# A change to a kernel

A Trainium2 kernel in raw Bass. Each change is traced through the code before it is run; then its result is given, and at the end why.

## The inputs

From the reference program:

~~~python
kernel_name = 'mk_decoder_preln_d1_seqx_r4_e64f81'
~~~

The reference program's inputs, by name, type and shape:

~~~text
x: float32 [8, 256, 512]
ctx_2048: float32 [8, 256, 512]
L0_attn_Wq: float32 [512, 512]
L0_attn_Wk: float32 [512, 128]
L0_attn_Wv: float32 [512, 128]
L0_attn_Wo: float32 [512, 512]
L0_xattn_ssm_kernel: float32 [32, 512]
L0_xattn_D: float32 [32]
L0_ffn_w_gate: float32 [2048, 512]
L0_ffn_w_up: float32 [2048, 512]
L0_ffn_w_down: float32 [512, 2048]
L0_ffn_subln_weight: float32 [2048]
~~~

## The kernel

This version passes the check below. Parts that the changes do not touch are left out, as marked.

~~~python
from contextlib import ExitStack
import concourse.bass as bass
from concourse import mybir
ALU = mybir.AluOpType
ACT = mybir.ActivationFunctionType
AX = mybir.AxisListType
BF16 = mybir.dt.bfloat16
F32 = mybir.dt.float32
F32R = mybir.dt.float32r
I32 = mybir.dt.int32
P = 128
B, T, C = 8, 256, 512
TT = T // P
CK = C // P
HKV, G, DH = 4, 4, 32
# ... lines 16 to 18 left out
L = C
LB = L // P
PAIRS = HD * (HD + 1) // 2
WIDE = 64
# ... lines 23 to 26 left out
FF = 2048
NT = B * TT
WCH = 12
PIECES = WCH * FF // C
LN_EPS, RMS_EPS, SUB_EPS, Q_EPS = 1e-5, 1.1920929e-07, 1e-6, 1e-5
RSQRT_GUESS = float(0x5F3759DF)
MAGIC = 12582912.0
class Signal:
    def __init__(self, sem, per):
        self.sem, self.per = sem, per
    def at(self, turn, n):
        return turn * self.per + n
def wait(eng, signal, turn, n):
# ... lines 40 to 45 stand in the diff
    def sb(name, shape, dt=F32):
        return ctx.enter_context(nc.sbuf_tensor(name, shape, dt))
    def sig(name, per=1):
        return Signal(ctx.enter_context(nc.semaphore(name)), per)
    NH = NV + TT * HQ
    wq_s, wv_s, wo_s = sb("wq_s", [P, CK, C]), sb("wv_s", [P, CK, P]), sb("wo_s", [P, CK, C])
# ... lines 52 to 55 left out
    xn, xt = sb("xn", [P, TT, C]), sb("xt", [P, CK, T])
    xn2 = sb("xn2", [P, TT, C])
# ... lines 58 to 60 left out
    qn, vn = sb("qn", [P, TT, C]), sb("vn", [P, TT, P])
# ... lines 62 to 68 left out
    osq = sb("osq", [P, C])
# ... lines 70 to 73 left out
    SB, MB, OB, TB = m.ps[:, 0:2, :], m.ps[:, 2:4, :], m.ps[:, 4:6, :], m.ps[:, 6:8, :]
    d_wv, d_wq, d_wo, d_x0, d_x1, d_x = (sig(n) for n in ("d_wv", "d_wq", "d_wo", "d_x0", "d_x1", "d_x"))
    d_k, d_kp = sig("d_k"), sig("d_kp")
    d_qx = [sig(f"d_qx{kv}", 4 * 16) for kv in range(HKV)]
    c_ident, c_half, c_ones, c_pad, c_kp = (sig(n) for n in ("c_ident", "c_half", "c_ones", "c_pad", "c_kp"))
    s_bn1, s_mv1, s_ve1, s_rs1, s_xn = sig("s_bn1", 2), sig("s_mv1", 2), sig("s_ve1"), sig("s_rs1"), sig("s_xn", 2)
    s_xt, s_xte, s_q, s_v = sig("s_xt", 2), sig("s_xte", 2), sig("s_q", 2), sig("s_v")
    s_sq, s_vn, s_khi, s_klo = sig("s_sq", 3), sig("s_vn"), sig("s_khi"), sig("s_klo")
    s_ssq, s_ve2, s_nr, s_qn, s_ks = sig("s_ssq", 2), sig("s_ve2"), sig("s_nr", 11), sig("s_qn", 2), sig("s_ks")
    s_qt, s_qhi, s_qlo, s_kt, s_kx = sig("s_qt", 2), sig("s_qhi", 2), sig("s_qlo", 2), sig("s_kt", 2), sig("s_kx", 2)
    s_sc, s_e, s_vo, s_den, s_pv = sig("s_sc", 16), sig("s_e", 16), sig("s_vo"), sig("s_den", 2), sig("s_pv", 2)
    s_rd, s_y, s_wo = sig("s_rd", 2), sig("s_y", 2), sig("s_wo", 2)
    s_sso, s_ve3, s_ro, s_x1 = sig("s_sso", 2), sig("s_ve3"), sig("s_ro"), sig("s_x1", 2)
    s_bn2, s_mv2, s_ve4, s_rs4, s_xn2 = sig("s_bn2", 2), sig("s_mv2", 2), sig("s_ve4"), sig("s_rs4"), sig("s_xn2", 2)
    s_q2t, s_q2e = sig("s_q2t", 2), sig("s_q2e", 2)
    d_ws = [sig("d_ws0"), sig("d_ws1")]
    s_abs = sig("s_abs", 2)
    c_sum, c_tot, c_mean, c_scale = (sig(n) for n in ("c_sum", "c_tot", "c_mean", "c_scale"))
# ... lines 92 to 95 left out
    def _(sp):
# ... lines 97 to 118 left out
        for r in range(2):
            sp.dma_start(wst[:, r, :].rearrange("p (b n) -> p b n", n=C),
                         wall[r * 4:(r + 1) * 4].rearrange("b p n -> p b n")).then_inc(d_ws[r].sem, 16)
        spread_q(1)
        with sp.Fori(2, B - 1) as i:
            spread_q(i)
            for r in range(2):
                wait(sp, s_abs, i - 2, r + 1)
                sp.dma_start(wst[:, r, :].rearrange("p (b n) -> p b n", n=C),
                             wall[bass.ds((i - 1) * 8 + r * 4, 4)].rearrange("b p n -> p b n")
                             ).then_inc(d_ws[r].sem, 16)
        spread_q(B - 1)
# ... lines 131 to 139 left out
    def _(pe):
        def x_transpose(i, t):
            wait(pe, s_xn, i, t + 1)
            for k in range(CK):
                mm = pe.transpose(TB[:, t, k * P:(k + 1) * P], xn[:, t, k * P:(k + 1) * P], m.ident[:])
            mm.then_inc(s_xt.sem, 1)
        def v(i, t):
            wait(pe, s_xte, i, t + 1)
            for k in range(CK):
                mm = pe.matmul(TB[:, 0, t * P:(t + 1) * P], xt[:, k, t * P:(t + 1) * P], wv_s[:, k, :],
                               start=(k == 0), stop=(k == CK - 1))
            if t == TT - 1:
                mm.then_inc(s_v.sem, 1)
        def q(i, t, k, bank=MB):
            mm = pe.matmul(bank[:, t, :], xt[:, k, t * P:(t + 1) * P], wq_s[:, k, :],
                           start=(k == 0), stop=(k == CK - 1))
            if k == CK - 1:
                mm.then_inc(s_q.sem, 1)
        def qk_transpose(i, after=True):
            wait(pe, s_klo, i, 1)
            for t in range(TT):
                wait(pe, s_qn, i, t + 1)
                if after:
                    wait(pe, s_q2e, i - 2, t + 1)
                for k in range(CK):
                    mm = pe.transpose(TB[:, t, k * P:(k + 1) * P], qn[:, t, k * P:(k + 1) * P], m.ident[:])
                mm.then_inc(s_qt.sem, 1)
            for kv in range(HKV):
                for t in range(TT):
                    mm = pe.transpose(MB[:, kv // 2, (kv % 2 * TT + t) * P:(kv % 2 * TT + t + 1) * P],
                                      kparts[:, t * HKV + kv, :, :, :].rearrange("p a b d -> p (a b d)"), m.ident[:])
                if kv % 2 == 1:
                    mm.then_inc(s_kt.sem, 1)
        def scores(i, n):
# ... lines 174 to 180 left out
            pe.matmul(SB[:, n % 2, :], kx[:, kv, s * P:(s + 1) * P].bitcast(F32R),
                      qx[:, kv, gp * C:(gp + 1) * C].bitcast(F32R), start=True, stop=True).then_inc(s_sc.sem, 1)
        def q2_transpose(i, t, has_next=True):
# ... lines 184 to 186 left out
            for k in range(CK):
                mm = pe.transpose(TB[:, t, k * P:(k + 1) * P], xn2[:, t, k * P:(k + 1) * P], m.ident[:])
            mm.then_inc(s_q2t.sem, 1)
        def sum_weights(i):
            for gp in range(2):
                for s in range(TT):
                    for kv in range(HKV):
                        if s == 0 and kv == 0:
                            wait(pe, s_e, i, 15 + gp)
                        mm = pe.matmul(SB[kv * DH:(kv + 1) * DH, gp, :], m.ones[:, 0:DH],
                                       pt[:, s, kv, gp * C:(gp + 1) * C], start=(s == 0), stop=(s == TT - 1))
                mm.then_inc(s_den.sem, 1)
        def sum_values(i):
            wait(pe, s_vo, i, 1)
            for gp in range(2):
                for s in range(TT):
                    for kv in range(HKV):
                        mm = pe.matmul(OB[kv * DH:(kv + 1) * DH, gp, :], vo[:, s, kv * DH:(kv + 1) * DH],
                                       pt[:, s, kv, gp * C:(gp + 1) * C], start=(s == 0), stop=(s == TT - 1))
                mm.then_inc(s_pv.sem, 1)
        def project(i, first):
            if first:
                pe.wait_ge(d_wo.sem, 16)
            for t in range(TT):
                for k in range(CK):
                    if t == 0 and k % 2 == 0:
                        wait(pe, s_y, i, k // 2 + 1)
                    mm = pe.matmul(OB[:, t, :], yt[:, k, t * P:(t + 1) * P], wo_s[:, k, :],
                                   start=(k == 0), stop=(k == CK - 1))
                mm.then_inc(s_wo.sem, 1)
        def turn(i, has_prev=True, has_next=True):
            makes_next = has_prev and has_next
            scores(i, 0)
            scores(i, 1)
            for t in range(TT):
                if makes_next:
                    x_transpose(i + 1, t)
                scores(i, 2 + t)
            for t in range(TT):
                if makes_next:
                    v(i + 1, t)
                scores(i, 4 + t)
            for n in range(TT * CK):
                if makes_next:
                    q(i + 1, n // CK, n % CK)
                scores(i, 6 + n)
            for t in range(TT):
                scores(i, 14 + t)
            sum_weights(i)
            for t in range(TT):
                if has_prev:
                    q2_transpose(i - 1, t, has_next)
            if not has_prev:
                wait(pe, s_qn, i + 1, 2)
            sum_values(i)
            if has_next:
                qk_transpose(i + 1, after=has_prev)
            else:
                pe.wait_ge(c_sum.sem, 1)
                pe.matmul(MB[:, 0, 0:3], m.ones[:], wsum[:], start=True, stop=True).then_inc(c_tot.sem, 1)
            project(i, not has_prev)
# ... lines 248 to 260 left out
        for k in range(CK):
            q(1, 0, k, bank=OB)
        qk_transpose(0, after=False)
        for k in range(CK):
            q(1, 1, k, bank=OB)
# ... lines 266 to 268 left out
        turn(0, has_prev=False)
        with pe.Fori(1, B - 2) as i:
            turn(i)
        turn(B - 2)
        turn(B - 1, has_next=False)
# ... lines 274 to 277 left out
        for t in range(TT):
            wait(pe, s_q2e, B - 2, t + 1)
            q2_transpose(B - 1, t, has_next=False)
    @block.scalar
    def _(act):
        def x_out(i, t):
            wait(act, s_xt, i, t + 1)
            act.copy(xt[:, :, t * P:(t + 1) * P], TB[:, t, :].rearrange("p (k t) -> p k t", k=CK)
                     ).then_inc(s_xte.sem, 1)
        def v_out(i, first=False):
# ... lines 288 to 290 left out
            act.copy(kparts[:, :, 0, :, :].bitcast(F32R),
                     v.rearrange("p (n d) -> p n d", d=DH)[:, :, None, :].broadcast_to([P, NV, 2, DH])
                     ).then_inc(s_khi.sem, 1)
            if not first:
                wait(act, s_vo, i - 1, 1)
            act.copy(vn.rearrange("p t n -> p (t n)"), v).then_inc(s_vn.sem, 1)
        def q_square(i, t, bank=MB):
            wait(act, s_q, i, t + 1)
            act.activation(sq[:, TT * P + t * C:TT * P + (t + 1) * C], bank[:, t, :], ACT.Square
                           ).then_inc(s_sq.sem, 1)
        def qk_out(i):
            for t in range(TT):
                wait(act, s_qt, i, t + 1)
                act.copy(qpart[0].rearrange("p (g t) -> p g t", g=G)[:, :, t * P:(t + 1) * P].bitcast(F32R),
                         TB[:, t, :].rearrange("p (k t) -> p k t", k=CK)).then_inc(s_qhi.sem, 1)
            for h in range(2):
                wait(act, s_kt, i, h + 1)
                act.copy(kx[:, 2 * h:2 * h + 2, :].rearrange("p k t -> p (k t)").bitcast(F32R), MB[:, h, :]
                         ).then_inc(s_kx.sem, 1)
        def exponential(i, n):
# ... lines 311 to 315 left out
            act.activation(pt[:, s, kv, gp * C:(gp + 1) * C], SB[:, n % 2, :],
                           ACT.Exp, scale=kscale[:, c:c + 1]).then_inc(s_e.sem, 1)
        def q2_out(i, t):
            wait(act, s_q2t, i, t + 1)
            act.copy(m.qo.rearrange("p l b n -> p l (b n)")[:, :, bass.ds(i * T + t * P, P)],
# ... lines 321 to 335 left out
        def turn(i, has_prev=True, has_next=True):
            makes_next = has_prev and has_next
            exponential(i, 0)
            exponential(i, 1)
            for t in range(TT):
                if makes_next:
                    x_out(i + 1, t)
                exponential(i, 2 + t)
            exponential(i, 4)
            if makes_next:
                v_out(i + 1)
            for n in range(5, 10):
                exponential(i, n)
            if makes_next:
                q_square(i + 1, 0)
            for n in range(10, 13):
                exponential(i, n)
            if makes_next:
                q_square(i + 1, 1)
            for n in range(13, 16):
                exponential(i, n)
            for t in range(TT):
                if has_prev:
                    q2_out(i - 1, t)
            if has_next:
                if has_prev:
                    weight_sums(i)
                qk_out(i + 1)
            project(i, has_prev)
        for t in range(TT):
            x_out(0, t)
        v_out(0, first=True)
# ... lines 368 to 374 left out
        for t in range(TT):
            q_square(1, t, bank=OB)
        turn(0, has_prev=False)
        with act.Fori(1, B - 2) as i:
# ... lines 379 to 384 left out
    def _(dve):
        def row(i, t):
            return m.x[:, bass.ds(t * B + i, 1), :].rearrange("p o c -> p (o c)")
        def layer_norm_stats(i, stats, mv, ve, bn, agg, var):
# ... lines 389 to 396 left out
            nc.vector.tensor_scalar(ve[:], mv[:, :, 1], LN_EPS, None, ALU.add).then_inc(var.sem, 1)
        def rows_in(i, first=False):
            layer_norm_stats(i, stats, mv, ve1, s_bn1, s_mv1, s_ve1)
            wait(dve, s_rs1, i, 1)
            for t in range(TT):
                if not first:
                    wait(dve, s_xt, i - 1, t + 1)
                nc.vector.tensor_scalar(xn[:, t, :], row(i, t), mv[:, t, 0:1], rs1[:, t:t + 1],
                                        ALU.subtract, ALU.mult).then_inc(s_xn.sem, 1)
# ... lines 406 to 412 left out
        def qk_norms(i):
            for part, (lo, hi) in enumerate(((0, NV + HQ), (NV + HQ, NH))):
                wait(dve, s_sq, i, part + 2)
                nc.vector.tensor_reduce(ssq[:, lo:hi], sq[:, lo * DH:hi * DH].rearrange("p (n d) -> p n d", d=DH),
                                        AX.X, ALU.add).then_inc(s_ssq.sem, 1)
            wait(dve, s_ssq, i, 2)
            nc.vector.tensor_scalar(ve2[:], ssq[:], 1.0 / DH, RMS_EPS, ALU.mult, ALU.add).then_inc(s_ve2.sem, 1)
# ... lines 420 to 423 left out
            nc.vector.tensor_scalar(rqk[:].bitcast(I32), nt[:].bitcast(I32), -1.0, RSQRT_GUESS, ALU.mult, ALU.add
                                    ).then_inc(s_nr.sem, 1)
            for k in range(3):
                wait(dve, s_nr, i, 3 * k + 2)
                nc.vector.tensor_tensor(nt[:], rqk[:], rqk[:], ALU.mult).then_inc(s_nr.sem, 1)
                wait(dve, s_nr, i, 3 * k + 3)
                nc.vector.scalar_tensor_tensor(nt[:], nt[:], -0.5, ve2[:], ALU.mult, ALU.mult).then_inc(s_nr.sem, 1)
                wait(dve, s_nr, i, 3 * k + 4)
                nc.vector.scalar_tensor_tensor(rqk[:], nt[:], 1.5, rqk[:], ALU.add, ALU.mult).then_inc(s_nr.sem, 1)
        def q_normalise(i, bank=MB):
            wait(dve, s_nr, i, 11)
            for t in range(TT):
                nc.vector.tensor_tensor(qn[:, t, :].rearrange("p (h d) -> p h d", d=DH),
                                        bank[:, t, :].rearrange("p (h d) -> p h d", d=DH),
                                        spread(rqk[:, NV + t * HQ:NV + (t + 1) * HQ], DH), ALU.mult
                                        ).then_inc(s_qn.sem, 1)
        def k_scales(i, first=False):
            if not first:
                wait(dve, s_e, i - 1, 16)
            nc.vector.tensor_scalar(kscale[:], rqk[:, 0:NV], 1.0, None, ALU.mult).then_inc(s_ks.sem, 1)
# ... lines 444 to 451 left out
        def invert_sums(i, gp):
            wait(dve, s_den, i, gp + 1)
            nc.vector.reciprocal(y[:, gp * C:(gp + 1) * C], SB[:, gp, :]).then_inc(s_rd.sem, 1)
        def outputs(i, gp):
            wait(dve, s_pv, i, gp + 1)
            wait(dve, s_rd, i, gp + 1)
            nc.vector.tensor_tensor(y[:, gp * C:(gp + 1) * C], OB[:, gp, :], y[:, gp * C:(gp + 1) * C], ALU.mult
                                    ).then_inc(s_y.sem, 1)
        def residual(i):
            wait(dve, s_sso, i, 2)
            nc.vector.tensor_scalar(ve3[:], sso[:], 1.0 / C, RMS_EPS, ALU.mult, ALU.add).then_inc(s_ve3.sem, 1)
            wait(dve, s_ro, i, 1)
            for t in range(TT):
                nc.vector.scalar_tensor_tensor(row(i, t), OB[:, t, :], ro[:, t:t + 1], row(i, t),
                                               ALU.mult, ALU.add).then_inc(s_x1.sem, 1)
# ... lines 467 to 469 left out
            for t in range(TT):
                nc.vector.tensor_scalar(xn2[:, t, :], row(i, t), mv2[:, t, 0:1], rs4[:, t:t + 1],
                                        ALU.subtract, ALU.mult).then_inc(s_xn2.sem, 1)
        def weight_sums():
            dve.wait_ge(s_abs.sem, WCH)
            nc.vector.tensor_reduce(wsum[:], m.wabs.rearrange("p (w k) -> p w k", w=3), AX.X, ALU.add
                                    ).then_inc(c_sum.sem, 1)
        def weight_means():
            dve.wait_ge(c_tot.sem, 1)
            nc.vector.tensor_scalar(m.wmean[:], MB[:, 0, 0:3], 1.0 / (FF * C), Q_EPS, ALU.mult, ALU.max
# ... lines 480 to 484 left out
        def turn(i, has_prev=True, has_next=True, rows=True):
            if has_next:
                k_low(i + 1)
                if rows:
                    rows_in(i + 2)
                qk_norms(i + 1)
                if not has_prev:
                    q_normalise(i + 1, bank=OB)
            else:
                weight_sums()
            invert_sums(i, 0)
            if has_next:
                if has_prev:
                    q_normalise(i + 1)
                k_scales(i + 1)
            outputs(i, 0)
            invert_sums(i, 1)
            outputs(i, 1)
            if has_next:
                q_low(i + 1)
            else:
                weight_means()
            residual(i)
        nc.vector.memset(half[:], -0.5).then_inc(c_half.sem, 1)
        nc.vector.memset(m.ones[:], 1.0).then_inc(c_ones.sem, 1)
        nc.vector.memset(m.magic[:, 0:1], MAGIC).then_inc(c_ones.sem, 1)
        nc.vector.memset(m.magic[:, 1:2], -MAGIC).then_inc(c_ones.sem, 1)
# ... lines 512 to 514 left out
        rows_in(0, first=True)
# ... lines 516 to 520 left out
        k_scales(0, first=True)
# ... lines 522 to 524 left out
        nc.vector.tensor_tensor(kp[:, P - 1:P], kp[:, P - 1:P], dk[:], ALU.add).then_inc(c_kp.sem, 1)
        turn(0, has_prev=False)
        with dve.Fori(1, B - 2) as i:
            turn(i)
        turn(B - 2, rows=False)
        turn(B - 1, has_next=False)
    @block.gpsimd
    def _(pool):
# ... lines 533 to 535 left out
        def values(i, first=False):
            wait(pool, s_vn, i, 1)
            if not first:
                wait(pool, s_pv, i - 1, 2)
            apart(pool)
            nc.gpsimd.tensor_copy(vo[:], vn[:]).then_inc(s_vo.sem, 1)
        def turn(i, has_next=True, rows=True):
            if rows:
                power(rs1, ve1, s_ve1, s_rs1, i + 2)
            if has_next:
                values(i + 1)
            power(ro, ve3, s_ve3, s_ro, i)
            power(rs4, ve4, s_ve4, s_rs4, i)
# ... lines 549 to 554 left out
        values(0, first=True)
        power(rs1, ve1, s_ve1, s_rs1, 1)
        turn(0)
        with pool.Fori(1, B - 2) as i:
            turn(i)
        turn(B - 2, rows=False)
        wait(pool, s_sc, B - 1, 16)
# ... lines 562 to 564 left out
        turn(B - 1, has_next=False, rows=False)
# ... lines 566 to 572 left out
def context_products(nc, m, r, first):
    c, kv = m.ctx[r][:], m.kv[r].rearrange("p l (b s) -> p (l b) s", s=PAIRS)
    n = HD // 2 - first
    whole = nc.gpsimd.tensor_tensor(window(kv, first, (PAIRS, LB * B), (1, n), (HD // 2, HD)),
                                    window(c, 0, (CW, LB * B), (0, n), (1, HD)),
                                    window(c, first, (CW, LB * B), (1, n), (1, HD)), ALU.mult)
    if first == 0:
        whole.then_inc(m.s_sq.sem, 1)
    return nc.gpsimd.tensor_tensor(kv[:, :, HD * HD // 2:PAIRS], c[:, :, 0:HD // 2], c[:, :, HD // 2:HD], ALU.mult)
def convolutions(pe, m, r):
    for lb in range(LB):
        for d in range(lb + 1):
            mm = pe.matmul(m.ps[:, LB * r + lb, :].rearrange("p (b s) -> p b s", s=WIDE)[:, :, 0:PAIRS],
# ... lines 586 to 588 left out
    return mm
def convolve(nc, ctx, m, ctxt, wall, krows):
    def sb(name, shape, dt=F32):
        return ctx.enter_context(nc.sbuf_tensor(name, shape, dt))
    def sig(name, per=1):
        return Signal(ctx.enter_context(nc.semaphore(name)), per)
    NB = LB * B
    wst = m.wst
    wt = m.wt.rearrange("p a (b n) -> p (a b) n", n=C)
# ... lines 598 to 601 left out
    d_wc = [sig(f"d_wc{s}") for s in range(3)]
    s_ys, s_qd, s_z1, s_z2, s_red = (sig(n) for n in ("s_ys", "s_qd", "s_z1", "s_z2", "s_red"))
    s_sq = m.s_sq
    s_rnd, s_tern = sig("s_rnd"), sig("s_tern")
    m.s_z1, m.s_red, m.s_tern, m.ys = s_z1, s_red, s_tern, ys
    PR, H = H2 // 2, HD // 2
    def sums(r):
        return m.ps[:, LB * r:LB * (r + 1), :].rearrange("p l (b s) -> p (l b) s", s=WIDE)
    def multiply(dve, h, r):
# ... lines 611 to 613 left out
        nc.vector.tensor_tensor(z[r][:, :, :, 0:H],
                                y[:, :, 0:H * HD].rearrange("p n (j d) -> p n j d", d=H),
                                window(q, 0, (2 * HD, NB), (1, HD), (1, H)), ALU.mult)
        nc.vector.tensor_tensor(z[r][:, :, :, H].rearrange("p n (a j) -> p n a j", j=H),
                                y[:, :, H * HD:PAIRS][:, :, None, :].broadcast_to([P, NB, 2, H]),
                                window(q, H, (2 * HD, NB), (H, 2), (1, H)), ALU.mult).then_inc(s_z1.sem, 1)
    def add_up(dve, h, r):
        dve.wait_ge(s_z1.sem, h + 1)
        dve.wait_ge(s_z2.sem, h + 1)
        apart(dve)
        nc.vector.tensor_reduce(qo[:, :, bass.ds(h * HD, HD)], z[r][:], AX.X, ALU.add).then_inc(s_red.sem, 1)
    def sync(sp):
# ... lines 626 to 632 left out
        def weights(i, s, first=False):
            if not first:
# ... lines 635 to 637 left out
        for s in range(3):
            weights(0, s, first=True)
        with sp.Fori(1, PR - 1) as i:
# ... lines 641 to 651 left out
    def gpsimd(pool):
        def multiply_shifted(h, r, first=False):
            pool.wait_ge(s_ys.sem, h + 1)
            pool.wait_ge(s_qd.sem, h + 1)
            if not first:
                pool.wait_ge(s_red.sem, h - 1)
            nc.gpsimd.tensor_tensor(z[r][:, :, :, HD - SHIFTS:HD].rearrange("p n j s -> p n s j"),
                                    window(ys[r][:], SHIFTS - 1, (SHIFTS * EW, NB), (EW - 1, SHIFTS), (1, HD)),
                                    window(qd[r][:], HD - 1, (2 * HD, NB), (-1, SHIFTS), (1, HD)), ALU.mult
                                    ).then_inc(s_z2.sem, 1)
        def turn(i, r, first=False):
            h = 2 * i + r
            pool.wait_ge(m.s_conv.sem, h - 1)
            pool.wait_ge(m.d_ctx[r].sem, 16 * (i + 1))
            context_products(nc, m, r, 1).then_inc(m.s_kv.sem, 1)
            multiply_shifted(h - 2, r, first)
        for r in range(2):
            turn(1, r, first=True)
        with pool.Fori(2, PR) as i:
# ... lines 671 to 674 left out
    def tensor(pe):
# ... lines 676 to 681 left out
        with pe.Fori(1, PR) as i:
# ... lines 683 to 685 left out
    def scalar(act):
        def empty(h, r, first=False):
            act.wait_ge(m.s_conv.sem, h + 1)
            if not first:
                act.wait_ge(s_z2.sem, h - 1)
            y = sums(r)[:, :, 0:H * HD].rearrange("p n (i d) -> p n d i", d=H)[:, :, 1:H, :]
            act.copy(ys[r][:, :, :, SHIFTS:SHIFTS + HD], y)
            act.copy(ys[r][:, :, :, 0:SHIFTS], y[:, :, :, HD - SHIFTS:HD]).then_inc(s_ys.sem, 1)
# ... lines 694 to 697 left out
        def double(h, r, first=False):
            if not first:
                act.wait_ge(s_z1.sem, h - 1)
                act.wait_ge(s_z2.sem, h - 1)
            act.copy(qd[r][:], qo[:, :, bass.ds(h * HD, HD)][:, :, None, :].broadcast_to([P, NB, 2, HD])
                     ).then_inc(s_qd.sem, 1)
        def ternary(i, s):
            n = 3 * i + s
            act.wait_ge(d_wc[s].sem, (i + 1) * 16)
            apart(act)
            act.activation(wst[:, s, :], wst[:, s, :], ACT.Identity, bias=m.magic[:, 0:1],
                           scale=m.wscale[:, bass.ds(n, 1)]).then_inc(s_rnd.sem, 1)
            act.wait_ge(s_rnd.sem, n + 1)
            apart(act)
            act.activation(wt[:, bass.ds(n, 1), :].rearrange("p o n -> p (o n)"),
                           wst[:, s, :], ACT.Sign, bias=m.magic[:, 1:2]).then_inc(s_tern.sem, 1)
        def turn(i, first=False):
            for r in range(2):
                empty(2 * i + r, r, first)
                squares(2 * i + r + 2, r, i + 2)
                ternary(i, 2 * r)
                double(2 * i + r + 2, r)
                if r == 0:
                    ternary(i, 1)
        for r in range(2):
            double(r, r, first=True)
        turn(0, first=True)
        with act.Fori(1, PR - 1) as i:
# ... lines 726 to 730 left out
    def vector(dve):
# ... lines 732 to 734 left out
        with dve.Fori(1, PR - 1) as i:
# ... lines 736 to 740 left out
def ffn(nc, ctx, m, g, out, multiply, add_up):
    def sb(name, shape, dt=F32):
        return ctx.enter_context(nc.sbuf_tensor(name, shape, dt))
    def two(name, shape, dt=F32):
        return [sb(f"{name}{r}", shape, dt) for r in range(2)]
    def sig(name, per=1):
        return Signal(ctx.enter_context(nc.semaphore("f_" + name)), per)
    IC = FF // C
    FK = FF // P
    gate_w, up_w = m.wt[:, 0:4, :], m.wt[:, 4:8, :]
    down_w = m.wt[:, 8:12, :].rearrange("p a (b n) -> p (a b) n", n=C)
    qo = m.qo.rearrange("p l b n -> p l (b n)")
    toep, kv0, kv1 = m.toep, m.kv[0].rearrange("p l n -> p (l n)"), m.kv[1].rearrange("p l n -> p (l n)")
    ys = [y.rearrange("p n d e -> p (n d e)") for y in m.ys]
    gb = m.wst.rearrange("p a n -> p (a n)")
    identb = sb("identb", [P, P], BF16)
# ... lines 757 to 763 stand in the diff
    rl, r2 = ([kv[:, r * C:(r + 1) * C] for r in range(2)] for kv in (kv0, kv1))
    a = [t[:] for t in toep]
    asq, ss = sb("asq", [P, C]), sb("ss", [P, IC])
    act_w = [m.big[:, 0:FF], m.big[:, FF:2 * FF]]
    act32 = m.big[:, 2 * FF:3 * FF]
    act8 = [y.bitcast(BF16)[:, 0:FF] for y in ys]
    act8t = two("act8t", [P, FK, P], BF16)
    mb4 = sb("mb4", [P, IC])
    cc, sm, var, r4, cr, mb, bm, rb, qs = (sb(n, [P, 1]) for n in (
        "cc", "sm", "var", "r4", "cr", "mb", "bm", "rb", "qs"))
# ... lines 774 to 780 stand in the diff
    s_turned, s_x2, s_bn, s_mv, s_ve, s_rs, s_xn = (sig(n) for n in (
        "turned", "x2", "bn", "mv", "ve", "rs", "xn"))
    s_mx, s_cl, s_rc, s_s127, s_cx, s_cx2, s_cf = (sig(n) for n in ("mx", "cl", "rc", "s127", "cx", "cx2", "cf"))
    s_x32, s_xq, s_xqt, s_xqe = (sig(n) for n in ("x32", "xq", "xqt", "xqe"))
    s_g, s_u, s_rl, s_r2, s_a, s_as, s_w, s_mb4 = (sig(n, IC) for n in ("g", "u", "rl", "r2", "a", "as", "w", "mb4"))
# ... lines 786 to 805 stand in the diff
        def place_next(t, half=0):
            wait(sp, s_turned, t - 1, 1)
            place(t, half)
        def store(t, r, half=0):
            wait(sp, s_fin, t, 1)
            sp.dma_start(outv[bass.ds(t * TT - half * (NT - 1), 1)].rearrange("o p c -> (o p) c"), ot[r][:]
                         ).then_inc(d_o[r].sem, 16)
        def turn_act(t, r):
# ... lines 814 to 846 stand in the diff
    def tensor(pe):
        def turn_conv_part(t, part=conv_part, bank=TB):
            if part is conv_part:
                wait(pe, d_place, t - 2, 16)
                wait(pe, s_x2, t - 1, 1)
# ... lines 852 to 863 stand in the diff
            if first:
                pe.wait_ge(m.s_tern.sem, PIECES)
            else:
                wait(pe, s_fin, t - 1, 1)
# ... lines 868 to 875 stand in the diff
                elif after:
                    wait(pe, s_a, t - 1, n + 3)
                for bank, wt, s in ((GB, gate_w, s_g), (UB, up_w, s_u)):
                    for k in range(CK):
                        mm = pe.matmul(bank[:, n % 2, :], xqt[r][:, k, :], wt[:, k, n * C:(n + 1) * C],
                                       start=(k == 0), stop=(k == CK - 1))
# ... lines 882 to 897 stand in the diff
            down(t, t % 2, NT // 2)
    def scalar(act):
        def relu(t, n):
            wait(act, s_g, t, n + 1)
            act.activation(rl[n % 2][:], GB[:, n % 2, :], ACT.Relu).then_inc(s_rl.sem, 1)
            wait(act, s_rl, t, n + 1)
            act.activation(r2[n % 2][:], rl[n % 2][:], ACT.Square).then_inc(s_r2.sem, 1)
        def square(t, n, after=True):
            wait(act, s_a, t, n + 1)
            if n >= 1:
                wait(act, s_as, t, n)
            elif after:
# ... lines 910 to 936 stand in the diff
            return m.x[:, bass.ds(t, 1), :].rearrange("p o c -> p (o c)")
        def rows_x2(t, bank=TB):
            wait(dve, s_turned, t, 1)
            nc.vector.tensor_tensor(row(t), bank, row(t), ALU.add).then_inc(s_x2.sem, 1)
        def rows_stats(t):
            wait(dve, s_x2, t, 1)
            apart(dve)
            nc.vector.bn_stats(st[:], row(t)).then_inc(s_bn.sem, 1)
        def rows_mean(t):
            wait(dve, s_bn, t, 1)
            apart(dve)
            nc.vector.bn_aggr(mv[:], st[:]).then_inc(s_mv.sem, 1)
# ... lines 949 to 956 stand in the diff
            nc.vector.tensor_reduce(mx[:], xn, AX.X, ALU.max, apply_absolute_value=True).then_inc(s_mx.sem, 1)
        def rows_scale(t):
            wait(dve, s_mx, t, 1)
            nc.vector.tensor_scalar(cl[:], mx[:], Q_EPS, None, ALU.max).then_inc(s_cl.sem, 1)
            wait(dve, s_cl, t, 1)
            nc.vector.reciprocal(rc[:], cl[:]).then_inc(s_rc.sem, 1)
            nc.vector.tensor_scalar(cx[:], cl[:], 1.0 / 127.0, None, ALU.mult).then_inc(s_cx.sem, 1)
            wait(dve, s_rc, t, 1)
# ... lines 965 to 977 stand in the diff
            if n >= 2 or after:
                tp, np_ = (t, n - 1) if n >= 2 else (t - 1, n - 1 + IC)
                wait(dve, s_as, tp, np_)
                wait(dve, s_w, tp, np_)
            nc.vector.tensor_tensor(a[n % 2][:], UB[:, n % 2, :], r2[n % 2][:], ALU.mult).then_inc(s_a.sem, 1)
        def greatest(t, n, r):
            wait(dve, s_w, t, n + 1)
            nc.vector.tensor_reduce(mb4[:, n:n + 1], act_w[r][:, n * C:(n + 1) * C], AX.X, ALU.max,
                                    apply_absolute_value=True).then_inc(s_mb4.sem, 1)
        def scale(t, r):
            cf = cf_all[:, bass.ds(t, 1)]
            wait(dve, s_as, t, IC)
            nc.vector.tensor_reduce(sm[:], ss[:], AX.X, ALU.add).then_inc(s_sm.sem, 1)
            nc.vector.tensor_scalar(cc[:], cf, cf, 1.0 / FF, ALU.mult, ALU.mult).then_inc(s_cc.sem, 1)
            wait(dve, s_cc, t, 1)
            wait(dve, s_sm, t, 1)
            nc.vector.tensor_scalar(var[:], sm[:], cc[:], SUB_EPS, ALU.mult, ALU.add).then_inc(s_var.sem, 1)
            wait(dve, s_mb4, t, IC)
            nc.vector.tensor_reduce(mb[:], mb4[:], AX.X, ALU.max).then_inc(s_mb.sem, 1)
        def scale_b(t, r):
            cf = cf_all[:, bass.ds(t, 1)]
            wait(dve, s_r4, t, 1)
            nc.vector.tensor_scalar(cr[:], r4[:], cf, None, ALU.mult).then_inc(s_cr.sem, 1)
            wait(dve, s_mb, t, 1)
            wait(dve, s_cr, t, 1)
            nc.vector.tensor_scalar(bm[:], mb[:], cr[:], Q_EPS, ALU.mult, ALU.max).then_inc(s_bm.sem, 1)
# ... lines 1004 to 1006 left out
            nc.vector.tensor_scalar(qs[:], rb[:], cr[:], 127.0, ALU.mult, ALU.mult).then_inc(s_qs.sem, 1)
            nc.vector.tensor_scalar(fd[r][:], bm[:], m.wmean[:, 2:3], 1.0 / 127.0, ALU.mult, ALU.mult
                                    ).then_inc(s_fd.sem, 1)
# ... lines 1010 to 1020 stand in the diff
                rows_scale(t + 1)
            if rows:
                rows_x2(t + 2)
            if after:
                greatest(t - 1, 3, 1 - r)
# ... lines 1026 to 1042 stand in the diff
                rows_norm(t + 2)
            chunk(t, 3)
            if rows:
# ... lines 1046 to 1055 stand in the diff
        dve.wait_ge(c_w3.sem, 1)
        odd, even = H2 - 1, H2 - 2
        dve.wait_ge(m.s_red.sem, even - 1)
        multiply(dve, even, 0)
        add_up(dve, even - 1, 1)
        rows_x2(0, first_banks[0])
        rows_stats(0)
        dve.wait_ge(m.s_red.sem, odd - 1)
        multiply(dve, odd, 1)
# ... lines 1065 to 1074 stand in the diff
        rows_mean(1)
        rows_var(1)
        schedule(turn, dve.Fori)
# ... lines 1078 to 1085 stand in the diff
            nc.gpsimd.tensor_tensor(out[:], var[:], half[:], ALU.pow).then_inc(done.sem, 1)
        def weigh(t, n, r):
            wait(pool, s_a, t, n + 1)
            nc.gpsimd.tensor_tensor(act_w[r][:, n * C:(n + 1) * C], a[n % 2][:], gb[:, n * C:(n + 1) * C], ALU.mult
                                    ).then_inc(s_w.sem, 1)
        def integers(t, r, after=True):
            wait(pool, s_a32, t, 1)
            if after:
# ... lines 1094 to 1110 stand in the diff
                                pattern=[[-1, P]], channel_multiplier=1).then_inc(c_ident.sem, 1)
        pool.wait_ge(c_half.sem, 1)
        power(rs, ve, s_ve, s_rs, 0)
        power(rs, ve, s_ve, s_rs, 1)
        pool.wait_ge(d_g.sem, 16)
        schedule(turn, pool.Fori)
        power(r4, var, s_var, s_r4, NT - 1)
        integers(NT - 1, 1)
# ... lines 1119 to 1121 left out
def decoder_layer(nc, x, ctxt, wq, wv, wo, ssm, dskip, wall, g, out):
    krows = nc.dram_tensor("krows", (H2, KROW), F32, kind="Internal").ap()
    with ExitStack() as ctx:
        def sb(name, shape, dt=F32):
            return ctx.enter_context(nc.sbuf_tensor(name, shape, dt))
        m = Memory()
        m.x = sb("x_all", [P, NT, C])
        m.qo = sb("qo", [P, LB, B, T])
        m.big = sb("big", [P, 8192])[:]
        m.ident, m.ones = sb("ident", [P, P]), sb("ones", [P, P])
        m.magic = sb("magic", [P, 2])
        m.wabs, m.wscale, m.wmean = sb("wabs", [P, WCH]), sb("wscale", [P, PIECES]), sb("wmean", [P, 3])
        m.ps = ctx.enter_context(nc.psum_tensor("ps", [P, 8, 512], F32))
        m.toep = [sb(f"toep{r}", [P, L]) for r in range(2)]
        m.kv = [sb(f"kv{r}", [P, LB, B * PAIRS]) for r in range(2)]
        m.ctx = [sb(f"ctx{r}", [P, LB * B, CW]) for r in range(2)]
# ... lines 1138 to 1144 left out
        m.wst = sb("wst2", [P, 4, C])
# ... lines 1146 to 1169 left out
def kernel(**inputs):
# ... lines 1171 to 1174 left out
    wq = f["L0_attn_Wq"].reshape(C, HKV, G, DH).transpose(0, 2, 1, 3).reshape(C, C)
    wo = f["L0_attn_Wo"].reshape(HKV, G, DH, C).transpose(1, 0, 2, 3).reshape(C, C)
    ctxt = f["ctx_2048"].transpose(2, 0, 1).reshape(LB, P, B, T)[:, ::-1].transpose(1, 0, 2, 3)
    ctxt = ctxt.reshape(P, LB * B, H2, HD).transpose(2, 0, 1, 3)
    ctxt = np.concatenate([ctxt, ctxt[..., 0:CW - HD]], -1).reshape(H2, P, LB * B * CW)
    wall = np.concatenate([
        f["L0_ffn_w_gate"].T.reshape(4, P, FF), f["L0_ffn_w_up"].T.reshape(4, P, FF),
        f["L0_ffn_w_down"].T.reshape(4, 4, P, C).transpose(0, 2, 1, 3).reshape(4, P, FF)])
    wall = wall.reshape(WCH, P, FF // C, C).transpose(0, 2, 1, 3).reshape(PIECES, P, C)
# ... lines 1184 to 1190 left out
    out = nc.dram_tensor("out_y", (B, T, C), F32, kind="ExternalOutput").ap()
# ... lines 1192 to 1194 left out
~~~

## The check

Each version is built for the chip and then run in the instruction-level simulator with its race detector on. The run must end, and the outputs must be finite and agree with the reference within bounds. A version can fail by a data race, a semaphore race, a deadlock, NaN or inf, wrong values, a read of memory that it has not written, or a refusal by the build. The simulator fills memory that was never written with NaN and refuses most reads of bytes that still belong to an earlier tile. The race detector takes semaphore waits and drains, with what follows from them, as order. Queue order serves between TensorE's matmuls and transposes, except in the row-tile case below; on another engine it does not order a compute instruction's write after an earlier compute instruction's read, whatever the distance. It also counts as data races, when nothing orders them, two engines on one PSUM bank and 32-partition quadrant, reads included; two matmuls from different row tiles of one tiling mode into one bank and quadrant; and two Pool instructions in which different Q7 cores both read or both write the same 16 partitions, the cores being counted from each operand's start partition. A wait on an engine's compute instruction covers its earlier compute instructions. Most reads of SBUF or PSUM bytes last written under another tensor's name are refused, padding included.

## Change 1, to the kernel above

~~~diff
--- before.py
+++ after.py
@@ -40,6 +40,8 @@
     eng.wait_ge(signal.sem, signal.at(turn, n))
 def apart(eng):
     eng.nop(nofuse=True)
+def some(n):
+    return not isinstance(n, int) or n > 0
 def spread(ap, n):
     return ap[:, :, None].broadcast_to([ap.shape[0], ap.shape[1], n])
 def attention(nc, ctx, m, x, ctxt, wq, wv, wo, ssm, dskip, wall, krows):
@@ -757,7 +759,7 @@
     half, w3 = sb("fhalf", [P, 1]), sb("w3", [P, 1])
     conv_part = sb("conv_part", [P, LB, P])
     st, mv, ve, rs = sb("st", [P, 6]), sb("mv3", [P, 2]), sb("ve", [P, 1]), sb("rs", [P, 1])
-    xq = two("xq", [P, C], BF16)
+    xq32, xq = sb("xq32", [P, C])[:], two("xq", [P, C], BF16)
     mx, cl, rc, s127, cx, cx2 = (sb(n, [P, 1]) for n in ("mx", "cl", "rc", "s127", "cx", "cx2"))
     cf_all = sb("cf_all", [P, NT])
     xqt = two("xqt", [P, CK, P], BF16)
@@ -774,7 +776,7 @@
     fd = two("fd", [P, 1])
     ot = two("ot", [P, C])
     GB, UB, TB, DB = m.ps[:, 0:2, :], m.ps[:, 2:4, :], m.ps[:, 4, :], m.ps[:, 7, :]
-    xn, xq32 = m.ps[:, 5, :], m.ps[:, 6, :]
+    xn = m.ps[:, 5, :]
     tbb = TB.bitcast(BF16)
     first_banks, first_rows = [GB[:, 0, :], GB[:, 1, :]], UB[:, 0, :].bitcast(BF16)
     d_g, c_ident, c_half, c_w3 = (sig(n) for n in ("g_in", "ident", "half", "w3"))
@@ -786,20 +788,22 @@
     s_sm, s_cc, s_var, s_r4, s_mb, s_cr, s_bm, s_rb, s_qs, s_fd = (sig(n) for n in (
         "sm", "cc", "var", "r4", "mb", "cr", "bm", "rb", "qs", "fd"))
     s_a32, s_a8, s_dn, s_fin = (sig(n) for n in ("a32", "a8", "dn", "fin"))
-    d_a8t = [sig("d_a8t0"), sig("d_a8t1")]
+    d_a8t, d_xqt = ([sig(f"d_{n}{r}") for r in range(2)] for n in ("a8t", "xqt"))
     d_place = sig("d_place", 16)
     d_o = [sig("d_o0"), sig("d_o1")]
     outv = out.rearrange("b (t p) c -> (b t) p c", p=P)
     def schedule(turn, fori):
         turn(0, 0, after=False, last=False)
         turn(1, 1, last=False)
-        turn(2, 0, stored=False)
-        turn(3, 1, stored=False)
-        with fori(2, NT // 2 - 1) as i:
+        turn(2, 0, pair=1, final_first=False)
+        turn(3, 1, pair=1)
+        turn(4, 0, pair=2)
+        turn(5, 1, pair=2, stores=1)
+        with fori(3, NT // 2 - 1) as i:
             for r in range(2):
-                turn(2 * i + r, r, pair=i)
-        turn(NT - 2, 0, pair=NT // 2 - 1, rows=False)
-        turn(NT - 1, 1, pair=NT // 2 - 1, rows=False, more=False)
+                turn(2 * i + r, r, pair=i, stores=i - 2 + r)
+        turn(NT - 2, 0, pair=NT // 2 - 1, stores=NT // 2 - 3, rows=False)
+        turn(NT - 1, 1, pair=NT // 2 - 1, stores=NT // 2 - 2, rows=False, more=False)
     def sync(sp):
         def place(t, half=0):
             sp.dma_start(conv_part[:], qo[:, :, bass.ds(t * T - half * (B * T - P), P)]).then_inc(d_place.sem, 16)
@@ -814,33 +818,53 @@
             wait(sp, s_a8, t, 1)
             apart(sp)
             sp.dma_start(act8t[r][:], act8[r], transpose=True).then_inc(d_a8t[r].sem, 16)
+        def turn_rows(t, r, first=False):
+            if not first:
+                wait(sp, s_u, t - 2, IC)
+                apart(sp)
+            wait(sp, s_xq, t, 1)
+            apart(sp)
+            sp.dma_start(xqt[r][:], xq[r][:], transpose=True).then_inc(d_xqt[r].sem, 16)
         sp.wait_ge(m.s_red.sem, H2 // 2)
         place(2)
         sp.wait_ge(m.s_tern.sem, PIECES)
         sp.dma_start(gb[:], g.rearrange("(o n) -> o n", o=1).broadcast_to([P, FF])).then_inc(d_g.sem, 16)
         place_next(3)
+        turn_rows(1, 1, first=True)
         place_next(4)
+        turn_rows(2, 0)
+        place_next(5)
         turn_act(0, 0)
-        for t in range(3):
-            place_next(t + 5)
-            turn_act(t + 1, (t + 1) % 2)
-            store(t, t % 2)
+        turn_rows(3, 1)
+        for t in range(3, 5):
+            place_next(t + 3)
+            turn_act(t - 2, t % 2)
+            turn_rows(t + 1, (t + 1) % 2)
+            store(t - 3, (t + 1) % 2)
         sp.wait_ge(m.s_red.sem, H2)
         place_next(B, 1)
-        turn_act(4, 0)
-        store(3, 1)
-        with sp.Fori(2, 4) as i:
+        turn_act(3, 1)
+        turn_rows(6, 0)
+        store(2, 0)
+        with sp.Fori(3, 5) as i:
             for r in range(2):
-                place_next(2 * i + r + 5, 1)
-                turn_act(2 * i + r + 1, 1 - r)
-                store(2 * i + r, r)
-        for t in range(B, B + 3):
-            place_next(t + 5, 1)
-            turn_act(t + 1, (t + 1) % 2)
-            store(t, t % 2, 1)
-        for t in range(B + 3, NT - 1):
-            turn_act(t + 1, (t + 1) % 2)
-            store(t, t % 2, 1)
+                place_next(2 * i + r + 3, 1)
+                turn_act(2 * i + r - 2, r)
+                turn_rows(2 * i + r + 1, 1 - r)
+                store(2 * i + r - 3, 1 - r)
+        place_next(13, 1)
+        turn_act(8, 0)
+        turn_rows(11, 1)
+        store(7, 1)
+        for t in range(11, NT - 1):
+            if t + 3 < NT:
+                place_next(t + 3, 1)
+            turn_act(t - 2, t % 2)
+            turn_rows(t + 1, (t + 1) % 2)
+            store(t - 3, (t + 1) % 2, 1)
+        for t in range(NT - 3, NT):
+            turn_act(t, t % 2)
+            store(t - 1, (t - 1) % 2, 1)
         store(NT - 1, 1, 1)
         for r in range(2):
             sp.wait_ge(d_o[r].sem, 16 * NT // 2)
@@ -852,12 +876,10 @@
             for k in range(LB):
                 mm = pe.transpose(bank[:, k * P:(k + 1) * P], part[:, k, :], m.ident[:])
             mm.then_inc(s_turned.sem, 1)
-        def turn_rows(t, r, bank=tbb, behind=True):
-            wait(pe, s_xq, t, 1)
-            if behind:
-                wait(pe, s_x2, t + 1, 1)
+        def turn_first_rows():
+            wait(pe, s_xq, 0, 1)
             for k in range(CK):
-                mm = pe.transpose(bank[:, k * P:(k + 1) * P], xq[r][:, k * P:(k + 1) * P], identb[:])
+                mm = pe.transpose(first_rows[:, k * P:(k + 1) * P], xq[0][:, k * P:(k + 1) * P], identb[:])
             mm.then_inc(s_xqt.sem, 1)
         def down(t, r, turned, first=False):
             pe.wait_ge(d_a8t[r].sem, turned * 16)
@@ -868,8 +890,11 @@
             for k in range(FK):
                 mm = pe.matmul(DB, act8t[r][:, k, :], down_w[:, k, :], start=(k == 0), stop=(k == FK - 1))
             mm.then_inc(s_dn.sem, 1)
-        def turn(t, r, after=True, last=True, rows=True, more=True, stored=True, pair=None):
-            wait(pe, s_xqe, t, 1)
+        def turn(t, r, after=True, last=True, rows=True, more=True, pair=0, stores=0, final_first=True):
+            if after:
+                pe.wait_ge(d_xqt[r].sem, (pair + r) * 16)
+            else:
+                wait(pe, s_xqe, t, 1)
             for n in range(IC):
                 if n >= 2:
                     wait(pe, s_a, t, n - 1)
@@ -882,16 +907,14 @@
                     mm.then_inc(s.sem, 1)
                 if n == 0 and rows:
                     turn_conv_part(t + 2)
-                if n == 2 and more:
-                    turn_rows(t + 1, 1 - r, behind=rows)
             if last:
-                down(t - 2, r, pair if stored else 1, first=not stored and r == 0)
+                down(t - 2, r, pair, first=not final_first)
         pe.wait_ge(m.s_red.sem, H2 // 2)
         pe.wait_ge(m.s_z1.sem, H2 - 1)
         for t in range(2):
             turn_conv_part(t, qo[:, :, t * T:t * T + P], first_banks[t])
         pe.wait_ge(c_ident.sem, 2)
-        turn_rows(0, 0, first_rows, behind=False)
+        turn_first_rows()
         pe.wait_ge(m.s_tern.sem, PIECES * 2 // 3)
         schedule(turn, pe.Fori)
         for t in (NT - 2, NT - 1):
@@ -910,27 +933,33 @@
                 wait(act, s_as, t - 1, IC)
                 wait(act, s_sm, t - 1, 1)
             act.activation(asq[:], a[n % 2][:], ACT.Square, accum_out=ss[:, n:n + 1]).then_inc(s_as.sem, 1)
-        def rows_out(t, r, bank=tbb):
-            wait(act, s_xqt, t, 1)
-            act.copy(xqt[r].rearrange("p k t -> p (k t)"), bank[:, 0:C]).then_inc(s_xqe.sem, 1)
+        def first_rows_out():
+            wait(act, s_xqt, 0, 1)
+            act.copy(xqt[0].rearrange("p k t -> p (k t)"), first_rows[:, 0:C]).then_inc(s_xqe.sem, 1)
+        def rows_scaled(t):
+            wait(act, s_s127, t, 1)
+            wait(act, s_xq, t - 1, 1)
+            act.activation(xq32, xn, ACT.Identity, bias=m.magic[:, 0:1], scale=s127[:]).then_inc(s_x32.sem, 1)
         def quantise(t, r):
             wait(act, s_qs, t, 1)
             act.activation(act32, act_w[r], ACT.Identity, bias=m.magic[:, 0:1], scale=qs[:]).then_inc(s_a32.sem, 1)
-        def turn(t, r, after=True, last=True, rows=True, more=True, stored=True, pair=None):
+        def turn(t, r, after=True, last=True, rows=True, more=True, pair=0, stores=0, final_first=True):
             relu(t, 0)
+            if after:
+                square(t - 1, 3)
             relu(t, 1)
+            if more:
+                rows_scaled(t + 1)
+            relu(t, 2)
             square(t, 0, after)
-            relu(t, 2)
             square(t, 1)
-            if more:
-                rows_out(t + 1, 1 - r)
             relu(t, 3)
-            square(t, 2)
             if after:
                 quantise(t - 1, 1 - r)
-            square(t, 3)
-        rows_out(0, 0, first_rows)
+            square(t, 2)
+        first_rows_out()
         schedule(turn, act.Fori)
+        square(NT - 1, 3)
         quantise(NT - 1, 1)
     def vector(dve):
         def row(t):
@@ -949,8 +978,10 @@
         def rows_var(t):
             wait(dve, s_mv, t, 1)
             nc.vector.tensor_scalar(ve[:], mv[:, 1:2], LN_EPS, None, ALU.add).then_inc(s_ve.sem, 1)
-        def rows_norm(t):
+        def rows_norm(t, first=False):
             wait(dve, s_rs, t, 1)
+            if not first:
+                wait(dve, s_x32, t - 1, 1)
             nc.vector.tensor_scalar(xn, row(t), mv[:, 0:1], rs[:], ALU.subtract, ALU.mult).then_inc(s_xn.sem, 1)
         def rows_greatest(t):
             wait(dve, s_xn, t, 1)
@@ -965,13 +996,13 @@
             nc.vector.tensor_scalar(s127[:], rc[:], 127.0, None, ALU.mult).then_inc(s_s127.sem, 1)
             wait(dve, s_cx, t, 1)
             nc.vector.tensor_scalar(cx2[:], cx[:], cx[:], w3[:], ALU.mult, ALU.mult).then_inc(s_cx2.sem, 1)
-        def rows_int(t, r):
-            wait(dve, s_s127, t, 1)
-            nc.vector.tensor_scalar(xq32, xn, s127[:], MAGIC, ALU.mult, ALU.add).then_inc(s_x32.sem, 1)
             wait(dve, s_cx2, t, 1)
             nc.vector.tensor_scalar(cf_all[:, bass.ds(t, 1)], cx2[:], cx[:], None, ALU.mult).then_inc(s_cf.sem, 1)
-            wait(dve, s_x32, t, 1)
-            nc.vector.tensor_scalar(xq[r][:], xq32, -MAGIC, None, ALU.add).then_inc(s_xq.sem, 1)
+        def first_rows_int():
+            wait(dve, s_s127, 0, 1)
+            nc.vector.tensor_scalar(xq32, xn, s127[:], MAGIC, ALU.mult, ALU.add).then_inc(s_x32.sem, 1)
+            wait(dve, s_x32, 0, 1)
+            nc.vector.tensor_scalar(xq[0][:], xq32, -MAGIC, None, ALU.add).then_inc(s_xq.sem, 1)
         def chunk(t, n, after=True):
             wait(dve, s_r2, t, n + 1)
             wait(dve, s_u, t, n + 1)
@@ -1010,11 +1041,13 @@
         def final(t, r, stores):
             wait(dve, s_dn, t, 1)
             wait(dve, s_fd, t, 1)
-            if stores is not None:
+            if some(stores):
                 dve.wait_ge(d_o[r].sem, stores * 16)
             nc.vector.scalar_tensor_tensor(ot[r][:], DB, fd[r][:], row(t), ALU.mult, ALU.add).then_inc(s_fin.sem, 1)
-        def turn(t, r, after=True, last=True, rows=True, more=True, stored=True, pair=None):
+        def turn(t, r, after=True, last=True, rows=True, more=True, pair=0, stores=0, final_first=True):
             chunk(t, 0, after)
+            if last and final_first:
+                final(t - 3, 1 - r, stores)
             if not after:
                 rows_norm(t + 1)
                 rows_greatest(t + 1)
@@ -1026,17 +1059,16 @@
             if rows:
                 rows_stats(t + 2)
             chunk(t, 1, after)
-            if not after:
-                rows_int(t + 1, 1 - r)
             if after:
                 scale(t - 1, 1 - r)
             if rows:
                 rows_mean(t + 2)
+                rows_var(t + 2)
+            if after:
+                wait(dve, s_mb, t - 1, 1)
+            greatest(t, 0, r)
             if after:
                 scale_b(t - 1, 1 - r)
-            if rows:
-                rows_var(t + 2)
-            greatest(t, 0, r)
             chunk(t, 2)
             greatest(t, 1, r)
             if rows:
@@ -1046,10 +1078,6 @@
                 rows_greatest(t + 2)
                 rows_scale(t + 2)
             greatest(t, 2, r)
-            if rows:
-                rows_int(t + 2, r)
-            if last:
-                final(t - 2, r, pair - 1 if stored else None)
         nc.vector.memset(half[:], -0.5).then_inc(c_half.sem, 1)
         nc.vector.tensor_scalar(w3[:], m.wmean[:, 0:1], m.wmean[:, 0:1], m.wmean[:, 1:2], ALU.mult, ALU.mult
                                 ).then_inc(c_w3.sem, 1)
@@ -1065,10 +1093,10 @@
         rows_mean(0)
         rows_var(0)
         add_up(dve, even, 0)
-        rows_norm(0)
+        rows_norm(0, first=True)
         rows_greatest(0)
         rows_scale(0)
-        rows_int(0, 0)
+        first_rows_int()
         rows_x2(1, first_banks[1])
         rows_stats(1)
         add_up(dve, odd, 1)
@@ -1078,8 +1106,8 @@
         greatest(NT - 1, 3, 1)
         scale(NT - 1, 1)
         scale_b(NT - 1, 1)
-        for t in (NT - 2, NT - 1):
-            final(t, t % 2, NT // 2 - 1)
+        for t in range(NT - 3, NT):
+            final(t, t % 2, t // 2)
     def gpsimd(pool):
         def power(out, var, ready, done, t):
             wait(pool, ready, t, 1)
@@ -1094,17 +1122,25 @@
                 wait(pool, s_dn, t - 2, 1)
             apart(pool)
             nc.gpsimd.tensor_scalar(act8[r][:], act32, 1.0, -MAGIC, ALU.mult, ALU.add).then_inc(s_a8.sem, 1)
-        def turn(t, r, after=True, last=True, rows=True, more=True, stored=True, pair=None):
+        def rows_integers(t, r, stored):
+            wait(pool, s_x32, t, 1)
+            if some(stored):
+                pool.wait_ge(d_xqt[r].sem, stored * 16)
+            apart(pool)
+            nc.gpsimd.tensor_scalar(xq[r][:], xq32, 1.0, -MAGIC, ALU.mult, ALU.add).then_inc(s_xq.sem, 1)
+        def turn(t, r, after=True, last=True, rows=True, more=True, pair=0, stores=0, final_first=True):
             weigh(t, 0, r)
+            weigh(t, 1, r)
             if after:
                 power(r4, var, s_var, s_r4, t - 1)
-            weigh(t, 1, r)
+            if more:
+                rows_integers(t + 1, 1 - r, pair)
             if rows:
                 power(rs, ve, s_ve, s_rs, t + 2)
             weigh(t, 2, r)
             weigh(t, 3, r)
             if after:
-                integers(t - 1, 1 - r, after=last and (stored or r == 1))
+                integers(t - 1, 1 - r, after=last and final_first)
         nc.gpsimd.memset(identb[:], 0.0).then_inc(c_ident.sem, 1)
         pool.wait_ge(c_ident.sem, 1)
         nc.gpsimd.affine_select(out=identb[:], in_=identb[:], compare_op=ALU.not_equal, fill=1.0, base=0,
~~~

### Trace

1. The hunks in order.
- `some(n)` is false only for an int of 0 or less.
- `xq32` leaves PSUM bank 6 for SBUF (2 KiB per partition). `xn` stays in bank 5.
- Two semaphores, `d_xqt[0..1]`, are added.
- `schedule` gets new `pair`, `stores` and `final_first` values.
- SP gains `turn_rows`, a DMA transpose from `xq[r]` to `xqt[r]`. Its place, act and store order is rewritten.
- PE keeps only `turn_first_rows`, and each turn after turn 0 now waits on `d_xqt`.
- ACT gains `rows_scaled` (bank 5 to `xq32`), and `square(t, 3)` moves into turn t+1.
- DVE: `rows_norm` waits on `s_x32`, `rows_int` goes, `final` runs three turns late instead of two, and the tail runs three finals.
- Pool gains `rows_integers`, which writes `xq`.

2. Can `xn` or `xq32` be overwritten early? `rows_scaled(t)` waits on `s_s127` (t) and `s_xq` (t-1), and Pool raises the latter after reading `xq32`. `rows_norm(t)` waits on `s_x32` (t-1), so ACT has left bank 5 before DVE writes it again. `s127` is rewritten only after that same wait. For row 0 DVE increments both semaphores; ACT's first increment of `s_x32` waits on `s_xq` of row 0, so the two producers are ordered. Closed.

3. Is `xq[r]` or `xqt[r]` reused too soon? Turn 2 makes `xq` of row 3 in buffer 1 and waits `d_xqt[1]` >= 16, which is row 1's transpose. Turn 7 (pair 3) makes row 8 in buffer 0 and waits 48: rows 2, 4 and 6. Turn 14 (pair 7) makes row 15 and waits 112: rows 1 to 13, seven transposes.
Turn 1 makes row 2 with `pair=0` and so without that wait. It follows `s_x32` of row 2, which comes after `relu(1, 1)`, itself behind PE's matmuls of turn 1 and so behind `turn_first_rows`.
`turn_rows(t)` waits `s_u, t - 2, IC`, by which point PE has read `xqt[r]` for both gate and up. PE's own wait `(pair + r) * 16` gives 16 for turn 1, 16 for turn 2, 32 for turn 3 and 128 for turn 15, as issued.

4. Is the transpose legal? It is bf16, 128 partitions, SBUF destination, issued from SP, and the same form as `turn_act`. The Trainium skill on DMA warns about two transposing streams; both uses here sit on SP's one stream. Pool's new op reads and writes SBUF only. Fine.

5. Does SP's order deadlock? In a middle step t=8 it places row 11 (needs PE turn 8, n=0), turns act 6 (Pool turn 7), turns rows 9 (Pool turn 8) and stores 5 (`final(5)` in DVE turn 8, after `down(5)` in PE turn 7). `down(5)` needs act 5, issued one step earlier.
At the start: rows 1, place 4, rows 2, place 5, act 0. PE turn 2 needs only rows 2 before its n=0, and `down(0)` needs act 0, which Pool finishes in turn 1.
At the end: acts 13, 14 and 15 interleave with stores 12, 13 and 14. Pool's `integers(15)` needs `s_dn` of 13, from PE turn 15. No cycle appears.

6. Do the moved compute steps cycle or race? `square(t-1, 3)` follows `relu(t, 0)`, while `chunk(t, 1)` needs it through `s_as`; `relu(t, 1)` comes after it, so the chain moves on. `greatest(t, 0)` now precedes `scale_b`, and the added wait on `s_mb` keeps `mb4[:, 0:1]` from being rewritten under the reduce. Pool's `power(r4)` stands behind `weigh(t, 1)`, which needs `chunk(t, 1)`, issued before `scale`. `act_w[r]` in turn t is rewritten after `s_a(t, 1)`, which waited `s_as(t-1, 3)`, later on ACT than `quantise(t-2)`. Ordered.

7. Are the store counts right? `final(2, 0)` in turn 5 waits 16 (store 0). Turn 7 has `final(4, 0)` with stores 2 (stores 0 and 2). Turn 14 has `final(11, 1)` with 5, turn 15 has `final(12, 0)` with 6. The tail's `t // 2` gives 6, 7 and 7. All agree.

8. With `final` a turn later, do its inputs still live? `DB` does: `down(t)` waits `s_fin` of t-1. `fd` is `two("fd", [P, 1])`, two slots by row parity, and `scale_b(t, r)` writes `fd[r]`.
Middle turn 8: `final(5, 1)` runs right after chunk 0, and `scale_b(7, 1)` overwrites `fd[1]` later in the turn. Intervening DVE waits, for instance on `s_mb`, cover the earlier read.
Turn 14: `final(11, 1)` first, then `scale_b(13, 1)` puts row 13's factor in `fd[1]`.
Turn 15: `final(12, 0)` reads `fd[0]`, then `scale_b(14, 0)` rewrites it.

9. The tail on DVE is `greatest(NT - 1, 3, 1)`, `scale(NT - 1, 1)`, `scale_b(NT - 1, 1)`, and then `for t in range(NT - 3, NT): final(t, t % 2, t // 2)`. `scale_b(15, 1)` writes row 15's factor into `fd[1]`. The next instruction group is `final(13, 1)`, which computes `DB * fd[1] + row(13)`. Row 13's factor was still unread there, so it is lost.
Does a wait stop this? `wait(dve, s_fd, 13, 1)` asks for 14, and the count is already 16. In the old code `final(13)` ran at the end of turn 15, before this `scale_b`; the change moved it past. The access is ordered, so it is no race, and it is finite.

10. How large is the error? `fd` is each token's clamped maximum times `wmean[2]` over 127, one value per partition. Block 13 therefore scales 128 tokens' feed-forward output by the factors of 128 other tokens. The maxima of squared-ReLU products differ notably from token to token, while the integers in `act8` were formed with the row's own factor. The attention residual stays right, and the feed-forward share of 128 of the 2048 tokens is off by the ratio of two tokens' maxima.

11. Growth in SBUF is about 2 KiB, and the total cannot be formed from the printed lines. Waits and buffers elsewhere close. The certain fault, on every schedule, is `fd[1]` being overwritten before `final(13, 1)`. The forecast is a run that ends with finite but wrong values in one block of 128 tokens.

Verdict before the run: it gives wrong values (chance of passing: 5 in 100).

### Result

The version failed with a data race.

~~~text
RaceCondition: Single-core race (core 0)
READ(fd1) without proper synchronization with prior op WRITE(fd1) which is DVE instruction #916, but this READ is only synchronized with DVE instructions through #914.
Prior Instruction I-4257 : DVE TensorScalarPtr out=[dt.float32@fd1_set:[[1, 128], [1, 1]]] in=[dt.float32@bm_set:[[1, 128], [1, 1]], dt.float32@wmean_set+2:[[3, 128], [1, 1]], 0.007874015748031496] op0=AluOpType.mult reverse0=False op1=AluOpType.mult reverse1=False apply_transpose=False is_tensor_scalar_addr=False is_scalar_tensor_tensor=False is_tensor_tensor_scan=False negate_second_output=False  update:S[f_fd]++1
Current Instruction I-4261 : DVE TensorScalarPtr wait:S[f_d_o1]>=96 out=[dt.float32@ot1_set:[[512, 128], [1, 512]]] in=[dt.float32@ps_set+3584:[[4096, 128], [1, 512]], dt.float32@fd1_set:[[1, 128], [1, 1]], dt.float32@x_all_set+6656:[[8192, 128], [1, 512]]] op0=AluOpType.mult reverse0=False op1=AluOpType.add reverse1=False apply_transpose=False is_tensor_scalar_addr=False is_scalar_tensor_tensor=True is_tensor_tensor_scan=False negate_second_output=False  update:S[f_fin]++1
~~~

## Trying a fix

Step 9 found this fault: write #916 is `scale_b(15, 1)` filling `fd1`; the reader is `final(13, 1)`, identified by `d_o1` >= 96 and row offset 6656. Its `s_fd` wait reaches only row 13, hence #914. `final(13, 1)` must precede that write.

~~~diff
--- before.py
+++ after.py
@@ -1104,8 +1104,9 @@
         rows_var(1)
         schedule(turn, dve.Fori)
+        final(NT - 3, 1, (NT - 3) // 2)
         greatest(NT - 1, 3, 1)
         scale(NT - 1, 1)
         scale_b(NT - 1, 1)
-        for t in range(NT - 3, NT):
+        for t in (NT - 2, NT - 1):
             final(t, t % 2, t // 2)
     def gpsimd(pool):
~~~

`final(13, 1)` now reads row 13's factor, and the later `s_mb` and `s_cr` waits in `scale_b(15, 1)` order the rewrite after that read. Its own needs, `down(13)` and store 11, depend on nothing later in DVE's tail, so no cycle appears. Store counts stay 6, 7 and 7. The remaining risk is a fault in the last rows or a numerical difference that the stopped run hid. Chance of passing: 88 in 100.

The patched version passed the check.

The run confirms that `final(13, 1)` ahead of row 15's `scale_b` cures the fault; the patched version was not run on a chip. `greatest` and `scale` of row 15 now also stand behind `s_dn` of row 13; by the printed code, just before `scale_b` would also do. "hence #914" is wrong: row 13's factor was written in turn 14, long before. #914 lies two DVE instructions before the write and is likely covered by a wait in left-out lines of `scale_b`.

## Why change 1 failed

The deciding rule comes from the message and the Trainium skill's VectorE page: issue order on DVE does not make a read after a write safe. Before the change, the `s_fd` wait covered the newest write to the slot.

The hazard is real on a chip: row 13 gets row 15's factor if the write lands first, its own only if the read is stale; this was not run.

The trace in hindsight. Step 9 found the right slot, rows and lines, then went wrong on "the count is already 16" and "The access is ordered, so it is no race". It took DVE issue order for completion of the write. The printed code guarantees only 15 there, from `scale_b(14, 0)`; 16 arrives when the write in question completes. The only other semaphores `final` waits on are `s_dn` and `d_o[r]`, neither of which is raised by DVE or by work that waits for that write.

The VectorE page's warning on same-engine reads of a `[P,1]` scalar would have shown this. The words "so it is lost" in step 9, step 10 and step 11 inherit the error: "The certain fault, on every schedule" is unfounded, since a stale read would return row 13's own factor. The wrong value is one outcome of the race, and the checker stops at the race first. The patched version passed, so nothing hid behind it in the check.

To carry over. When a consumer is delayed past a later producer of the same buffer slot on one engine other than TensorE, compare the count it waits for with the count that the newest write to that slot raises: a lower count leaves a data race even on one queue, unless another wait or an explicit drain covers that write. Where the older value is wanted, as here, a higher count would only make the newer value certain; the read has to come before that write.
